# A change to a kernel

A Trainium2 kernel in raw Bass. Each change is traced through the code before it is run; then its result is given, and at the end why.

## The kernel

This version passes the check below. Parts that the changes do not touch are left out, as marked.

~~~python
import numpy as np
import math
import concourse.bass as bass
from concourse import mybir
from contextlib import ExitStack
F32, BF16, I32, U32 = mybir.dt.float32, mybir.dt.bfloat16, mybir.dt.int32, mybir.dt.uint32
F32R = mybir.dt.float32r
ALU, ACT, AX = mybir.AluOpType, mybir.ActivationFunctionType, mybir.AxisListType
P = 128
L, D, H, DH = 1024, 256, 16, 16
DC = D // P
G = 4
HALF = 512
KC = L // P
UPB = H // G
STEPS = (L // HALF) * KC
SPB = UPB * STEPS
LEAD = STEPS + 6
# ... lines 19 to 23 left out
PAIRS_U = G // 2
STACK_DMAS = 2 * (len(Q_RUNS) + len(K_RUNS))
FIRST_STACK_DMAS = 2 * NTERM * G
FIRST_X, FIRST_Y = 16 * 3, 16 * 2
NSTK = 3
NBR, NAR, NPR = 3, 2, 3
VW = DH + 1
PV_LAG = 2
TOP12 = -4096
EPS = 1e-5
NE, HID, NG, TOPK = 32, 128, 2, 2
RSQRT_SEED = 0x5F3759DF
def n_tiles(tokens):
    return (tokens * TOPK + NE * (P - 1)) // P
def n_early(tokens):
    return -(-((tokens - L) * TOPK - NE * (P - 1)) // P)
def n_covered(b):
    return ((b + 1) * L * TOPK + NE * (P - 1)) // P
def const_layout(nb):
    at, out = 0, {}
    for name, width in (("ident", P), ("iota", max(n_tiles(nb * L), nb * NE)), ("scan", KC), ("pid", 1), ("spots", TOPK)):
        out[name] = (at, width)
        at += width
    return out, at
SBUF_FROM, SBUF_TO = 16512, 229344
WCHUNK = 8
def paced(steps):
    due = [next(steps, None)]
    def run(n):
        while due[0] is not None and due[0] <= n:
            due[0] = next(steps, None)
    return run
def schedule(nb):
    b_jobs, a_jobs = {}, {}
    put = lambda jobs, t, *job: jobs.setdefault(t, []).append(job)
    for b in range(nb):
# ... lines 60 to 66 stand in the diff
        for i in range(KC):
            put(b_jobs, start - 7 + i, "V", b, i)
        if b == nb - 1:
            continue
        at = chain_at(nb, b)
        for i in range(KC):
            put(a_jobs, at["O"] + i, "O", b, i)
        for i in range(KC // 2):
            put(b_jobs, at["T"] + i // at["rate"], "T", b, i)
            put(a_jobs, at["L"] + i // at["rate"], "L", b, i)
        put(a_jobs, at["R"], "R", b)
    put(a_jobs, chain_at(nb, nb - 2)["E"], "E")
    return b_jobs, a_jobs
# ... lines 80 to 87 stand in the diff
                  rank_sums=50, choices=52, table=53, E=55)
        rate = 2
    return dict({name: end + t for name, t in at.items()}, rate=rate)
def list_at(nb, b, t):
# ... lines 92 to 98 stand in the diff
NSET = 5
SPILL = 3 * P
LISTS = NG * TOPK
QUARTERS = 4
QUARTER = L // QUARTERS
HEADS, LONE_HEADS = (0, 2, 1, 3), (0, 1, 2, 3)
MAX_STEPS, NORM_STEPS, TOP_STEPS, ROUTE_STEPS, RANK_STEPS = 2, 2 * KC + 13, 2 * KC * NG + 2, 8, 11
SPLIT_STEPS = 8
SPILL_STEPS = 5
LAST_RANK_STEPS = 13
NXG, NXT, NY, NBK = 8, 3, 6, 4
NSP = 2 * NY
DEN_AT, NORM_AT, O_AT, SCALE_AT, T_AT, L_AT, TOP_AT, R_AT = 2, 10, 15, 26, 27, 31, 36, 44
OWNER_AT, LIST_AT, MARK_AT, STAGE_AT, W1_AT = (58, 68), (51, 84), 41, 33, 84
FIRST_AT, LAST_AT, ADD_LAG = 9, 7, 4
AHEAD = 8
NGU, HT_LAG, DOWN_LAG = 3, 2, 3
TWO_Y = OWNER_AT[1] + 4
def home(nb):
    return nb * L - 2 * P
def region(nb):
    return P + home(nb)
def list_rows(nb):
    return NE * region(nb) + 2 * SPILL
def scatter_rows(pool, source, g, kk, index, dram):
    return pool.indirect_dma_start(dram["rows"][g], bass.IndirectOffsetOnAxis(ap=index, axis=0), source, None)
def program(nc, nb, dram, cols, width):
    b_jobs, a_jobs = schedule(nb)
    n_steps = SPB * nb
    first = min(b_jobs)
    steps_end = n_steps + PV_LAG
    n_units = UPB * nb
    n_blank = NG * NE // BLANK
    heads_of = lambda t: HEADS if t + LEAD < n_steps else LONE_HEADS
    tokens = nb * L
    TT = nb * KC
# ... lines 135 to 138 left out
    for t in range(first, steps_end):
        if 0 <= t < n_steps:
# ... lines 141 to 143 left out
        for job in b_jobs.get(t, []):
            b_no[job] = nb_all
            nb_all += 1
        if 0 <= t + LEAD < n_steps:
            a_no[("A", t + LEAD)] = na_all
            na_all += 2
        for job in a_jobs.get(t, []):
            a_no[job] = na_all
            na_all += 1
        if t + LEAD == n_steps - 1:
            b_lone, a_lone = nb_all, na_all
    with ExitStack() as ctx:
        ps = lambda name, shape: ctx.enter_context(nc.psum_tensor(name, shape, F32))
        sem = lambda name: ctx.enter_context(nc.semaphore(name))
        class Region:
            def __init__(self, at, end):
                self.at, self.end = at, end
            def tensor(self, name, shape, dt=F32):
                t = nc.alloc_sbuf_tensor_at(name + "_sb", shape, dt, offset=self.at)
                self.at += -(-math.prod(shape[1:]) * (2 if dt == BF16 else 4) // 32) * 32
                assert self.at <= self.end, (name, self.at, self.end)
# ... lines 165 to 254 left out
                return lone_ring[i], None, max(a for a in range(a_lone) if a % NAR == 0)
            return lone_ring[i % len(lone_ring)], n - len(lone_ring), None
        def a_place(n):
            if n < a_lone:
                return ps_a[n % NAR], n - NAR
            return ps_a[1], n - 1 if n > a_lone else max(a for a in range(a_lone) if a % NAR == 1)
        s_par, s_xt, s_y = sem("parameters_in"), sem("x_t_in"), sem("y_in")
        s_set, s_ones = sem("constants_made"), sem("ones_made")
        s_bfill, s_bdrain = sem("b_filled"), sem("b_drained")
        s_afill, s_adrain = sem("a_filled"), sem("a_drained")
        s_pv, s_ocp = sem("pv_done"), sem("o_copied")
        s_den = sem("den_moved")
        s_oraw = sem("o_raw_out")
        s_swap, s_parts = sem("swapped_in"), sem("parts_out")
        s_pool, s_mask = sem("pool_step"), sem("upper_parts_made")
        s_stack = [sem(f"stack_in{i}") for i in range(NSTK)]
        s_mrow = sem("max_rows_in")
        s_max, s_recip, s_norm = sem("max_parts_made"), sem("reciprocals_made"), sem("norm_step")
        s_scaled = sem("rows_scaled")
        s_top, s_route, s_rank = sem("top2_step"), sem("route_step"), sem("rank_step")
        s_x1 = sem("x1_out")
        s_eexp = sem("router_exp")
        s_blank, s_spill = sem("blank_out"), sem("spill_step")
        s_stage, s_marked = [sem(f"stage_in{i}") for i in range(2)], sem("stage_marked")
        s_list = [sem(f"rows_listed{i}") for i in range(2)]
        s_table, s_owner = sem("table_step"), sem("owners_made")
        consts = keep["consts"]
        last_use = lambda b: max(slot for slot, which, t in uses if which and t // KC == b)
        scale_at = lambda b: last_use(b) + ADD_LAG + 5
        out_at = lambda b: scale_at(b) + KC // 2 + 1
        con = lambda name: consts[:, cols[name][0]:cols[name][0] + cols[name][1]]
        pool_no = {}
        k_step = lambda b, c: SPB * b + (-48, -16)[c]
        pool_order = []
        for b in range(nb):
            for c in range(DC):
# ... lines 291 to 297 stand in the diff
                    pool_order.append((list_at(nb, b, t)[0], "list", (b, t)))
        pool_order.sort(key=lambda x: x[0])
        count = 0
        for _, name, args in pool_order:
            pool_no[(name, args)] = count
            count += {"split": SPLIT_STEPS, "bias_y": 1, "norm_o": 2 * DC, "choose": 0, "rank_sums": 0, "list": 0}[name]
        norm_o_done = lambda b: pool_no[("norm_o", (b,))] + 2 * DC
        split_done = lambda n: pool_no[("split", divmod(n, DC))] + SPLIT_STEPS
        listed_before = lambda b, t: 16 * (LISTS * (b * KC // 2 + (t // 2 if b < nb - 2 else 0)) + (TOPK * (t // 2) if b == nb - 2 else 0))
        stack_full = lambda u: 16 * (STACK_DMAS * (u // NSTK + 1) + (FIRST_STACK_DMAS - STACK_DMAS if u % NSTK == 0 else 0))
        def wait_swapped(eng, b, c, which):
            n = b * DC + c
            if (n, which) == (0, 1):
                eng.wait_ge(s_y, FIRST_Y)
            else:
                eng.wait_ge(s_swap, 16 * 2 * (2 * n + which + (n == 0)))
        def rotate(eng, b, c, which):
            at = pool_no[("split", (b, c))] + 3 * which
            f = feat[which]
            eng.wait_ge(s_bdrain, b_no[("QK"[which], b, c, QUARTERS - 1)] + 1)
            wait_swapped(eng, b, c, which)
            swapped = swapped_of(b, c, which)
            eng.tensor_tensor(f[:, :], f[:, :], trig[:, 0, :], ALU.mult).then_inc(s_pool, 1)
            eng.tensor_tensor(swapped, swapped, trig[:, 1, :], ALU.mult).then_inc(s_pool, 1)
            eng.wait_ge(s_pool, at + 2)
            eng.tensor_tensor(f[:, :], f[:, :], swapped, ALU.add).then_inc(s_pool, 1)
        def lower(eng, b, c, which):
            n = b * DC + c
            eng.wait_ge(s_mask, 2 * n + which + 1)
            if n:
                eng.wait_ge(s_parts, 16 * 2 * n)
            if n == 1:
                eng.wait_ge(s_stack[0], stack_full(0))
            eng.tensor_tensor(parts[which][:, 1, :], feat[which][:, :], parts[which][:, 0, :],
                              ALU.subtract).then_inc(s_pool, 1)
        def upper(vec, b, c, which):
# ... lines 334 to 343 left out
        def norm_o(eng, b):
            at = pool_no[("norm_o", (b,))]
# ... lines 346 to 352 left out
        def choose(pool, b):
# ... lines 354 to 367 left out
        def rank_sums(pool, b):
            at = RANK_STEPS * b
            get = lambda x: x.rearrange("p (g e t) -> p g e t", g=NG, t=KC)
# ... lines 371 to 375 left out
            pool.tensor_tensor(get(totals[:, :]), get(totals[:, :]),
                              keep["counts"][:, b, :, :].unsqueeze(3).to_broadcast([P, NG, NE, KC]), ALU.add).then_inc(s_rank, 1)
            pool.wait_ge(s_rank, at + 4)
            pool.tensor_tensor(keep["counts"][:, b + 1, :, :], keep["counts"][:, b, :, :],
                              get(incl[:, :])[:, :, :, KC - 1], ALU.add).then_inc(s_rank, 1)
            pool.wait_ge(s_rank, at + 5)
            pool.tensor_tensor(rr, rr, get(totals[:, :]).rearrange("p g e t -> p g t e"), ALU.add).then_inc(s_rank, 1)
# ... lines 383 to 386 left out
        def o_out(eng, u):
            b, g = divmod(u, UPB)
            eng.wait_ge(s_ocp, 2 * (u + 1))
            if g == 0 and b >= 2:
                eng.wait_ge(s_afill, a_no[("O", b - 2, KC - 1)] + 1)
# ... lines 392 to 417 left out
        def attention_sync(sp):
# ... lines 419 to 425 left out
            def swap(b, c, which):
# ... lines 427 to 429 left out
                elif (b, c) != (0, 0):
# ... lines 431 to 474 left out
            def den_out(b):
# ... lines 476 to 491 left out
            def residual(b):
                if b:
                    sp.wait_ge(s_x1, 16 * b)
                    sp.wait_ge(s_bfill, b_no[("T", b - 1, KC // 2 - 1)] + 1)
# ... lines 496 to 498 left out
            def x1_out(b):
                sp.wait_ge(s_scaled, KC * (b + 1))
                sp.dma_start(dram["x1"][b * L:(b + 1) * L, :].rearrange("(t p) d -> p t d", p=P),
                             y[:, :, :]).then_inc(s_x1, 16)
            def stage_in(b, t):
# ... lines 504 to 507 left out
                sp.dma_start(stage[t % 2][:, :, 0:D], dram["x1"][m * P:(m + 1) * P, :].unsqueeze(1).to_broadcast([P, TOPK, D])
                             ).then_inc(s_stage[t % 2], 16)
            def first_gate_up(c):
                sp.wait_ge(s_bfill, b_no[("V", nb - 1, KC - 1)] + 1)
                sp.wait_ge(s_pool, split_done(nb * DC - 1))
                sp.wait_ge(s_parts, 16 * 2 * nb * DC)
                if c >= 6:
                    sp.wait_ge(s_bfill, b_no[("S", STEPS * (n_units - 2) - 1, heads_of(STEPS * (n_units - 2) - 1)[-1])] + 1)
                load_gate_up(sp, 0, c)
            def first_down(c):
                if c < 4:
                    sp.wait_ge(s_bfill, b_no[("S", STEPS * (n_units - 1) - 1, heads_of(STEPS * (n_units - 1) - 1)[-1])] + 1)
                elif c < 6:
                    sp.wait_ge(s_afill, a_no[("O", nb - 2, KC - 1)] + 1)
                else:
                    sp.wait_ge(s_afill, a_no[("L", nb - 2, KC // 2 - 1)] + 1)
                load_down(sp, 0, c)
            def first_rows():
                for n in range(2):
                    load_rows(sp, n)
            turns = []
            for i in range(n_blank):
                turns.append(((i + 1) * (n_steps - 8) / (n_blank + 1) + 0.5, 9, blank, (i,)))
            for b in range(nb):
                for c in range(DC):
                    t = k_step(b, c)
                    turns.append((t + 1, 0, swap, (b, c, 0)))
                    turns.append((t + 3, 0, swap, (b, c, 1)))
                    turns.append((t + 13, 0, parts_out, (b, c, 0)))
                    turns.append((t + 14, 0, parts_out, (b, c, 1)))
                    for g in (2 * c, 2 * c + 1):
                        u = UPB * b + g
                        if u:
                            turns.append((max(t + 15, STEPS * (u - 2) + 1), 1, stack, (u,)))
                        else:
                            turns.append((t + 12, 0, first_stack, ()))
# ... lines 544 to 550 stand in the diff
                        at, rate = list_at(nb, b, t)
                        turns.append((at - 1.5 * LISTS / rate, 7, stage_in, (b, t)))
            for u in range(n_units):
                turns.append((STEPS * u - 3, 2, max_row, (u,)))
                if u + 1 < n_units:
                    turns.append((STEPS * (u + 1) + 2, 3, o_out, (sp, u)))
            start = SPB * (nb - 1)
            for c, at in enumerate((5, 8, 11, 14, 17, 20, 33, 35)):
                turns.append((start + at, 8, first_gate_up, (c,)))
            for c, at in ((4, 37), (5, 38), (6, 46), (7, 47), (0, 49), (1, 50), (2, 51), (3, 52)):
                turns.append((start + at, 8, first_down, (c,)))
            turns.append((n_steps - 0.5, 9, first_rows, ()))
            turns.sort(key=lambda x: (x[0], x[1]))
            for _, _, transfer, args in turns:
                transfer(*args)
        def attention_gpsimd(pool):
            for i in range(NSTK):
                for n, lo in enumerate((SIDE // 2, SIDE + SIDE // 2)):
                    pool.memset(k_stack[i][lo:lo + SIDE // 2, :, :], -1.0).then_inc(s_ones, 1)
            pool.wait_ge(s_ones, 2 * NSTK)
            pool.memset(v_sb[0][:, :], 1.0).then_inc(s_ones, 1)
            pool.wait_ge(s_ones, 2 * NSTK + 1)
            pool.memset(v_sb[1][:, :], 1.0).then_inc(s_ones, 1)
            pool.wait_ge(s_ones, 2 * NSTK + 2)
            pool.memset(ones_bf[:, :], 1.0).then_inc(s_ones, 1)
            pool.wait_ge(s_ones, 2 * NSTK + 3)
            pool.memset(blank_row[:, :], 0.0).then_inc(s_ones, 1)
            pool.wait_ge(s_ones, 2 * NSTK + 4)
            pool.wait_ge(s_par, 16 * 7)
            for _, name, args in pool_order:
                if name == "split" and args == (0, 0):
                    pool.wait_ge(s_pool, SPLIT_STEPS)
                elif name == "split":
                    rotate(pool, *args, 0)
                    rotate(pool, *args, 1)
                    lower(pool, *args, 0)
                    lower(pool, *args, 1)
                elif name == "bias_y":
# ... lines 589 to 592 left out
                elif name == "norm_o":
                    norm_o(pool, *args)
                elif name == "choose":
                    choose(pool, *args)
                elif name == "rank_sums":
                    rank_sums(pool, *args)
                elif name == "list":
# ... lines 600 to 609 left out
                    for n, (g, kk) in enumerate((g, kk) for g in range(NG if b < nb - 2 else 1) for kk in range(TOPK)):
                        pool.wait_ge(s_pv, min(step - 1 + n // rate, n_steps))
                        scatter_rows(pool, rows[:, kk, :], g, kk, listed[:, kk, g, at:at + 1], dram).then_inc(s_list[t % 2], 16)
        def attention_scalar(act):
# ... lines 614 to 628 left out
            def values(b, i):
                src = arrived()
                if b >= 2:
                    act.wait_ge(s_pv, SPB * (b - 1))
                act.activation(v_sb[b % 2][:, i * H * VW:(i + 1) * H * VW].rearrange("p (h d) -> p h d", d=VW)[:, :, 0:DH],
                               src[:, 0:D].rearrange("p (h d) -> p h d", d=DH), ACT.Copy).then_inc(s_bdrain, 1)
            def columns(b, i):
# ... lines 636 to 638 left out
                else:
                    act.wait_ge(s_pv, SPB * (b + 1))
# ... lines 641 to 647 left out
            for t in range(first, steps_end):
                if t == k_step(0, 0) + 1:
                    first_stack()
                for k in range(2):
                    if 0 <= t < n_steps:
                        for j in heads_of(t)[2 * k:2 * k + 2]:
# ... lines 654 to 656 left out
                            act.activation(probs[t % NPR][:, j, :], src[:, :], ACT.Exp,
                                           scale=float(DH) ** -0.5).then_inc(s_bdrain, 1)
                    n = t - PV_LAG
                    if k == 0 and 0 <= n < n_steps and n % KC == KC - 1:
# ... lines 661 to 665 left out
                for name, *args in b_jobs.get(t, []):
                    if name in ("Q", "K"):
                        features("QK".index(name), *args)
                    elif name == "V":
                        values(*args)
                    elif name == "T":
# ... lines 672 to 674 left out
                for b in range(nb - 1):
                    at = chain_at(nb, b)
                    i, n = t - at["scale"], 1 if at["rate"] == 1 else 4
                    if 0 <= i < KC // n:
                        act.wait_ge(s_norm, NORM_STEPS * (b + 1))
                        for a in range(n * i, n * i + n):
                            act.activation(y[:, a, :], y[:, a, :], ACT.Identity, bias=shift[:, a:a + 1],
                                           scale=rstd[:, a:a + 1]).then_inc(s_scaled, 1)
                    if t == at["exp"]:
                        act.wait_ge(s_top, TOP_STEPS * (b + 1))
                        act.activation(exps[:, :], shifted[:, :], ACT.Exp).then_inc(s_eexp, 1)
        def attention_tensor(pe):
            b_next, a_next = [0], [0]
            def b_tile():
# ... lines 689 to 693 left out
                elif b_last >= 0:
# ... lines 695 to 742 left out
            def route(b, i):
                out = a_tile()
                pe.wait_ge(s_bdrain, b_no[("T", b, i)] + 1)
                for a in range(2):
                    for dc in range(DC):
                        ins = pe.matmul(out[:, 0, a * NG * NE:(a + 1) * NG * NE], x1_of(b)[:, 2 * i + a, dc, :], router[:, dc, :],
                                        start=dc == 0, stop=dc == DC - 1)
                ins.then_inc(s_afill, 1)
            def count(b):
                out = a_tile()
                pe.wait_ge(s_route, ROUTE_STEPS * (b + 1))
                for half, lhs in enumerate((ones_bf, tri_bf)):
# ... lines 755 to 783 left out
            def pv(t, lo, hi):
# ... lines 785 to 787 left out
                if lo == 0:
                    pe.wait_ge(s_bdrain, b_no[("S", t, heads_of(t)[-1])] + 1)
                    if t % SPB == 0:
# ... lines 791 to 800 left out
            for t in range(first, steps_end):
                if t == 0:
                    pe.wait_ge(s_set, NSET)
                ta = t + LEAD
                in_a, in_b = 0 <= ta < n_steps, 0 <= t < n_steps
                for k in range(2):
# ... lines 807 to 812 left out
                    if 0 <= t - PV_LAG < n_steps:
                        if in_a and 0 < (t - PV_LAG) % KC < KC - 1 and not b_jobs.get(t) and not a_jobs.get(t):
                            pv(t - PV_LAG, k * HALF // 2, (k + 1) * HALF // 2)
                        elif k == 0:
                            pv(t - PV_LAG, 0, HALF)
                for name, *args in b_jobs.get(t, []):
                    if name in ("Q", "K"):
                        features("QK".index(name), *args)
                    elif name == "V":
                        values(*args)
                    elif name == "T":
# ... lines 824 to 826 left out
                for name, *args in a_jobs.get(t, []):
                    if name == "O":
                        project_out(*args)
                    elif name == "L":
                        route(*args)
                    elif name == "R":
                        count(*args)
                    else:
                        early_owners()
        def attention_vector(vec):
            filled = [0]
            def arrived():
                filled[0] += 1
                vec.wait_ge(s_afill, filled[0])
                return a_place(filled[0] - 1)[0]
            def add_heads(b, i):
                src = arrived()
                vec.wait_ge(s_pool, pool_no[("bias_y", (b,))] + 1)
                vec.tensor_tensor(y[:, i, :], src[:, 0, 0:D], y[:, i, :], ALU.add).then_inc(s_adrain, 1)
            def take_logits(b, i):
                src = arrived()
                n = 2 * NG * NE
                vec.tensor_copy(logits[:, 2 * NG * i:2 * NG * (i + 1), :],
                                src[:, 0, 0:n].rearrange("p (a e) -> p a e", e=NE)).then_inc(s_adrain, 1)
            def take_counts(b):
                src = arrived()
                vec.tensor_copy(totals[:, :].rearrange("p (g e t) -> p g t e", g=NG, t=KC),
                                src[:, 0, :].rearrange("p (g t e) -> p g t e", g=NG, t=KC)).then_inc(s_rank, 1)
                vec.tensor_copy(rank_of[:, :], src[:, 1, :]).then_inc(s_adrain, 1)
            def take_early():
                src = arrived()
                vec.tensor_copy(early_row[:, :], src[0:2, 0, 0:P]).then_inc(s_adrain, 1)
            def split_max(u):
                vec.wait_ge(s_adrain, a_no[("A", STEPS * (u + 1) - 1)] + 2)
                if u:
                    vec.wait_ge(s_bfill, b_no[("M", u - 1)] + 1)
                vec.tensor_scalar(max_parts[:, :, 0, :].bitcast(I32), maxima[u % 2][:, :, :].bitcast(I32), TOP12, None,
                                  ALU.bitwise_and).then_inc(s_max, 1)
                vec.wait_ge(s_max, MAX_STEPS * u + 1)
                vec.tensor_tensor(max_parts[:, :, 1, :], maxima[u % 2][:, :, :], max_parts[:, :, 0, :],
                                  ALU.subtract).then_inc(s_max, 1)
# ... lines 868 to 874 stand in the diff
                yield 6
            def norm(b):
                at = NORM_STEPS * b
# ... lines 878 to 884 stand in the diff
                    yield 1
                vec.wait_ge(s_norm, at + 2 * KC)
                yield from inverse_root(vec, s_norm, at + 2 * KC, mean_var[:, :, 1], rstd, half_var, newton)
                vec.wait_ge(s_norm, at + 2 * KC + 12)
                vec.scalar_tensor_tensor(shift[:, :], mean_var[:, :, 0], -1.0, rstd[:, :], ALU.mult, ALU.mult).then_inc(s_norm, 1)
                yield 1
            def top2(b):
                n = KC * NG
                at = TOP_STEPS * b
                vec.wait_ge(s_adrain, a_no[("L", b, KC // 2 - 1)] + 1)
                for i in range(n):
                    vec.max(top_val[:, i, :], logits[:, i, :]).then_inc(s_top, 1)
                    yield 1
                vec.wait_ge(s_top, at + n)
                for i in range(n):
                    vec.max_index(top_idx[:, i, :], top_val[:, i, :], logits[:, i, :]).then_inc(s_top, 1)
                    yield 1
                vec.tensor_tensor(shifted[:, 0:n * NE].rearrange("p (a e) -> p a e", e=NE), logits[:, :, :],
                                  top_val[:, :, 0:1].to_broadcast([P, n, NE]), ALU.subtract).then_inc(s_top, 1)
                yield 6
                vec.tensor_tensor(shifted[:, n * NE:], top_val[:, :, 1], top_val[:, :, 0], ALU.subtract).then_inc(s_top, 1)
                yield 1
            def route(b):
                n = KC * NG
                at = ROUTE_STEPS * b
                vec.wait_ge(s_eexp, b + 1)
                vec.tensor_reduce(denom[:, :], exps[:, 0:n * NE].rearrange("p (a e) -> p a e", e=NE), AX.X, ALU.add).then_inc(s_route, 1)
                yield 6
                vec.wait_ge(s_route, at + 1)
                vec.reciprocal(denom[:, :], denom[:, :]).then_inc(s_route, 1)
                yield 1
            def marks(b):
                half = slice(b % 2 * KC, (b % 2 + 1) * KC)
                vec.wait_ge(s_route, ROUTE_STEPS * b + 6)
                for kk in range(TOPK):
                    vec.tensor_tensor(hot[kk][:, :, :, :],
                                      con("iota")[:, 0:NE].unsqueeze(1).unsqueeze(1).to_broadcast([P, NG, KC, NE]),
                                      keep["expert"][:, kk, :, half].unsqueeze(3).to_broadcast([P, NG, KC, NE]),
                                      ALU.is_equal).then_inc(s_route, 1)
                    yield 6
            def ranks(b):
                at = RANK_STEPS * b
                vec.wait_ge(s_rank, at + 1)
                vec.wait_ge(s_adrain, a_no[("R", b)] + 1)
                vec.tensor_tensor_scan(incl[:, :], scan_bf[:, :], totals[:, :], 0.0, ALU.mult, ALU.add).then_inc(s_rank, 1)
                yield 6
            def early_table():
                vec.wait_ge(s_rank, RANK_STEPS * (nb - 1))
                for _ in owner_table(vec, 0, True):
                    yield 1
            def ranks_of_choices(b):
                at = RANK_STEPS * b
                half = slice(b % 2 * KC, (b % 2 + 1) * KC)
                rr = rank_of[:, :].rearrange("p (g t e) -> p g t e", g=NG, t=KC)
                ii = incl[:, :].rearrange("p (g t e) -> p g t e", g=NG, t=KC)
                vec.wait_ge(s_rank, at + 8)
                vec.tensor_reduce(keep["rank"][:, 0, :, half], ii, AX.X, ALU.add).then_inc(s_rank, 1)
                yield 6
                vec.tensor_reduce(keep["rank"][:, 1, :, half], rr, AX.X, ALU.add).then_inc(s_rank, 1)
                yield 6
                vec.wait_ge(s_rank, at + 10)
                if b >= 2:
                    for i in range(2):
                        vec.wait_ge(s_list[i], 16 * LISTS * KC // 2 * (b - 1))
                vec.scalar_tensor_tensor(listed[:, :, :, half], keep["expert"][:, :, :, half], float(region(nb)),
                                         keep["rank"][:, :, :, half], ALU.mult, ALU.add).then_inc(s_rank, 1)
                yield 1
            chores = [(STEPS * u - 6, 0, split_max(u)) for u in range(n_units)]
# ... lines 953 to 967 stand in the diff
                        break
                    chore = min(ready, key=lambda x: (x[1] != 0, x[0]))
                    cost = next(chore[2], None)
                    if cost is None:
                        chores.remove(chore)
                    else:
                        room -= cost
            vec.wait_ge(s_par, 16 * 7)
            vec.memset(keep["counts"][:, 0, :, :], float(P)).then_inc(s_set, 1)
            for kk in range(TOPK):
                vec.tensor_scalar(keep["place"][:, kk, :], con("iota")[:, 0:nb * KC], float(TOPK * P), con("spots")[:, kk:kk + 1],
                                  ALU.mult, ALU.add).then_inc(s_set, 1)
            vec.tensor_copy(tri_bf[:, :], tri).then_inc(s_set, 1)
            vec.tensor_copy(scan_bf[:, :].rearrange("p (n t) -> p n t", t=KC),
                            con("scan").unsqueeze(1).to_broadcast([P, NG * NE, KC])).then_inc(s_set, 1)
            vec.wait_ge(s_set, NSET)
            for which in range(2):
                rotate(vec, 0, 0, which)
                upper(vec, 0, 0, which)
            for which in range(2):
                lower(vec, 0, 0, which)
            for t in range(first, steps_end):
                ta = t + LEAD
                if 0 <= ta < n_steps:
                    u, i = divmod(ta, STEPS)
                    if i == 0 and u >= 2:
                        vec.wait_ge(s_max, MAX_STEPS * (u - 1))
                    for k in range(2):
# ... lines 996 to 1002 stand in the diff
                    elif name == "L":
                        take_logits(*args)
                    elif name == "R":
# ... lines 1006 to 1011 stand in the diff
        x_rows += [sb(f"x_rows{i}", [P, ROW]) for i in range(2, NXG)]
        x_cols = [sb(f"x_cols{i}", [P, DC, P]) for i in range(NXT)]
        gate = [sb(f"gate{i}", [P, HID]) for i in range(NGU)]
        hidden = [sb(f"hidden{i}", [P, HID]) for i in range(NGU)]
        hidden_t = [sb(f"hidden_t{i}", [P, P]) for i in range(2)]
        y_rows = [sb(f"y_rows{i}", [P, D]) for i in range(NY)]
        back = [sb(f"back{i}", [P, TOPK, ROW]) for i in range(NBK)]
        more = Region(o_feat_at, o_feat_at + 16 * L)
        back += [more.tensor(f"back{i}", [P, TOPK, ROW]) for i in range(NBK, 2 * NBK)]
        spare = sb("spare", [P, 2, NG, P])
        owner_row = [sb(f"owner_row{g}", [4, P], I32) for g in range(NG)]
        spot = [sb(f"spot{i}", [P, 1], I32) for i in range(NSP)]
        stats2, mean_var2 = sb("stats2", [P, 2, KC, 6]), sb("mean_var2", [P, 2, KC, 2])
        rstd2, half_var2, newton2, shift2 = (sb(n, [P, 2, KC]) for n in ("rstd2", "half_var2", "newton2", "shift2"))
        weights0, weights1 = Region(w0_at, w1_at), Region(w1_at, t_at)
        w_gu = [weights0.tensor("w_gu0", [P, WGU]), weights1.tensor("w_gu1", [P, WGU])]
        w_d = weights0.tensor("w_d", [P, (NE + WE) * WD])
        down_at = lambda g: (WE if g == 0 else 0) * WD
        acc = w_gu[0][:, :].rearrange("p (t d) -> p t d", d=D)
        pair_of = lambda x: x.rearrange("p (k d) -> p k d", k=TOPK)
        ring = [b[:, :, 0:D] for b in back[0:NBK]] + [pair_of(w_d[:, (NE * WD + i * TOPK * D):(NE * WD + (i + 1) * TOPK * D)]) for i in range(2)]
        at_end = [pair_of(w_gu[1][:, i * TOPK * D:(i + 1) * TOPK * D]) for i in range(KC)]
        cut_room = Region(w1_at, w1_at + 16 * L)
        ones = cut_room.tensor("ones", [P, P])
        cuts_in = [cut_room.tensor(f"cuts_in{h}", [P, P]) for h in range(2)]
        spare_at = cut_room.tensor("spare_at", [P, 2])
        def table_room(room, S, halves):
            return dict(whole=room("whole", [P, S], I32), bounds=room("bounds", [P, NE + S]), ones=room("table_ones", [P, S]),
                        width=room("width", [P, S]), ends=room("ends", [P, S]), off=room("off", [P, S]),
                        below=room("below", [P, halves, S]), picked=room("picked", [P, halves, S]),
                        **{name: room("table_" + name, [P, halves, NE]) for name in ("mine", "part")},
                        **{name: room("table_" + name, [P, halves]) for name in ("ids", "seg", "base", "first", "held", "moved")})
        early_room = Region(totals_at, totals_at + 16 * HALF)
        early_owner = early_room.tensor("early_owner", [P, 2])
        early_table_room = table_room(lambda name, *x: early_room.tensor("early_" + name, *x), NE, 1)
        table_of_all = table_room(cut_room.tensor, nb * NE, 2)
# ... lines 1048 to 1050 left out
        def owner_table(vec, g, early):
# ... lines 1052 to 1056 left out
            ids, seg, base, first, held, moved = (k[x][:, :] for x in ("ids", "seg", "base", "first", "held", "moved"))
# ... lines 1058 to 1117 left out
            if not early:
                step(vec.tensor_tensor(part, mine, each(keep["counts"][:, nb, g, :], NE), ALU.mult))
                yield
                step(vec.tensor_reduce(held, part, AX.X, ALU.add))
# ... lines 1122 to 1126 left out
                step(vec.tensor_tensor(held, first, held, ALU.min))
                yield
                step(vec.scalar_tensor_tensor(moved, held, float(region(nb)), moved, ALU.is_gt, ALU.mult))
                yield
                step(vec.tensor_tensor(again_of[g][:, :], first, held, ALU.subtract))
                yield
                step(vec.tensor_tensor(first, held, moved, ALU.add))
# ... lines 1134 to 1143 left out
        for job, slot in ([(("O", i), O_AT + i) for i in range(KC)] + [(("T", i), T_AT + i) for i in range(KC // 2)]
                          + [(("L", i), L_AT + i) for i in range(KC // 2)] + [(("R", i), R_AT + i) for i in range(2)]
# ... lines 1146 to 1151 left out
        for t in range(TT):
            b, i = divmod(t, KC)
            uses.append((NT + FIRST_AT + 2 * t, 0, t))
            uses.append((NT + n_covered(b) + LAST_AT + (2 if b < nb - 2 else 1) * i, 1, t))
        uses.sort()
        use_no = {(which, t): n for n, (_, which, t) in enumerate(uses)}
        assert all(use_no[0, t] < use_no[1, t] for t in range(TT))
        in_ring = [n for n, (_, which, t) in enumerate(uses) if not (which and t >= TT - KC)]
        place_of = {n: i for i, n in enumerate(in_ring)}
# ... lines 1161 to 1184 left out
        staged_at = [t if b == nb - 1 else t % NBK for _, b, t in relist]
        use_of_place = [staged_at[:m + 1].count(staged_at[m]) for m in range(len(relist))]
        def attention_over(eng):
            eng.wait_ge(s_pv, n_steps)
# ... lines 1189 to 1214 left out
        def owners_known(eng, n):
            if n == 0:
                eng.wait_ge(s_adrain, na_all)
            elif n == EARLY:
                eng.wait_ge(s_cdrain, c_no["W", 0] + 1)
            elif n == NT:
                eng.wait_ge(s_cdrain, c_no["W", 1] + 1)
        def load_rows(sp, n):
# ... lines 1223 to 1228 left out
            elif n == 2:
                attention_over(sp)
            elif n == EARLY:
                all_listed(sp, 2 * KC)
            elif n == NT:
# ... lines 1234 to 1237 left out
            row, _, at, col = owner_at(n)
            at = sp.value_load(row[at:at + 1, col:col + 1], min_val=0, max_val=list_rows(nb) - P)
            sp.dma_start(x_rows[n % NXG][:, :], dram["rows"][g][bass.ds(at, P), :]).then_inc(s_x[n % NXG], 16)
        def finish_sync(sp):
            def load_stage(m):
# ... lines 1243 to 1246 left out
                sp.dma_start(back[i][:, :, 0:D], dram["x1"][n * P:(n + 1) * P, :].unsqueeze(1).to_broadcast([P, TOPK, D])
                             ).then_inc(s_again[i], 16)
            def chain():
# ... lines 1250 to 1262 left out
                sp.dma_start(dram["x1"][b * L:(b + 1) * L, :].rearrange("(t p) d -> p t d", p=P),
# ... lines 1264 to 1273 left out
            def weights():
                for i, c in enumerate((0, 1, 4, 5, 6, 7, 2, 3)):
# ... lines 1276 to 1287 left out
            def combined():
                for n, (slot, which, t) in enumerate(uses):
# ... lines 1290 to 1300 left out
                    if n in place_of:
# ... lines 1302 to 1304 left out
                        if which == 0:
                            sp.dma_start(acc[:, t, :], dram["x1"][t * P:(t + 1) * P, :]).then_inc(s_use[r], 16)
# ... lines 1307 to 1367 left out
        def finish_scalar(act):
# ... lines 1369 to 1386 left out
            def drains():
                for i in range(KC // 2):
                    yield T_AT + i + 1
                    act.wait_ge(s_cfill, c_no[("T", i)] + 1)
                    act.activation(x1_of(b)[:, 2 * i:2 * i + 2, :, :], ps_id[:, :].rearrange("p (a b c) -> p a b c", a=2, b=DC),
                                   ACT.Copy).then_inc(s_cdrain, 1)
            def chain():
# ... lines 1394 to 1396 left out
                for i in range(2):
                    yield SCALE_AT + i
                    act.wait_ge(s_norm, NORM_STEPS * nb)
                    for a in range(4 * i, 4 * i + 4):
                        act.activation(y[:, a, :], y[:, a, :], ACT.Identity, bias=shift[:, a:a + 1],
                                       scale=rstd[:, a:a + 1]).then_inc(s_scaled, 1)
# ... lines 1403 to 1405 left out
            def finish():
                for b in range(nb):
                    for i in range(KC):
# ... lines 1409 to 1412 left out
                        act.activation(acc[:, t, :], acc[:, t, :], ACT.Identity, bias=shift2[:, b % 2, i:i + 1],
                                       scale=rstd2[:, b % 2, i:i + 1]).then_inc(s_fin, 1)
# ... lines 1415 to 1435 left out
        def finish_tensor(pe):
# ... lines 1437 to 1446 left out
            def gate_up(n, e):
# ... lines 1448 to 1450 left out
                elif g == 1 and i < NE and i % WE == 0:
# ... lines 1452 to 1465 left out
            def down(n, e):
# ... lines 1467 to 1469 left out
                elif g == 1 and i < NE and i % WE == 0:
# ... lines 1471 to 1474 left out
                elif n > 0:
# ... lines 1476 to 1491 left out
            def route(i):
                for a in range(2):
                    for dc in range(DC):
                        ins = pe.matmul(ps_id[:, a * NG * NE:(a + 1) * NG * NE], x1_of(b)[:, 2 * i + a, dc, :], router[:, dc, :],
                                        start=dc == 0, stop=dc == DC - 1)
                ins.then_inc(s_cfill, 1)
# ... lines 1498 to 1511 left out
            def chain(n):
# ... lines 1513 to 1515 left out
                if name == "O":
                    project_out(i)
                elif name == "T":
                    transpose_x1(i)
                elif name == "L":
                    route(i)
                elif name == "R":
                    count(i)
                elif name == "W":
# ... lines 1525 to 1527 left out
            def load_expert(n):
                owners_known(pe, n)
                row, at, _, col = owner_at(n)
# ... lines 1531 to 1548 left out
        def finish_vector(vec):
# ... lines 1550 to 1555 left out
            def drains():
                for i in range(KC):
                    yield O_AT + i + 1
                    drained("O", i)
# ... lines 1560 to 1568 left out
                drained("R", 0)
# ... lines 1570 to 1572 left out
                drained("R", 1)
# ... lines 1574 to 1584 left out
            def chain():
# ... lines 1586 to 1599 left out
                for i in range(KC):
                    yield O_AT + i + 1
                    vec.wait_ge(s_cdrain, c_no["O", i] + 1)
# ... lines 1603 to 1609 left out
                for i, _ in enumerate(inverse_root(vec, s_norm, at + 2 * KC, mean_var[:, :, 1], rstd, half_var, newton)):
# ... lines 1611 to 1637 left out
                choose(vec, b)
# ... lines 1639 to 1646 left out
                get = lambda x: x.rearrange("p (g e t) -> p g e t", g=NG, t=KC)
# ... lines 1648 to 1651 left out
                vec.wait_ge(s_cdrain, c_no["R", 0] + 1)
# ... lines 1653 to 1658 left out
                vec.tensor_tensor(get(totals[:, :]), get(totals[:, :]),
                                  keep["counts"][:, b, :, :].unsqueeze(3).to_broadcast([P, NG, NE, KC]), ALU.add).then_inc(s_rank, 1)
                vec.tensor_tensor(keep["counts"][:, nb, :, :], keep["counts"][:, b, :, :],
                                  get(incl[:, :])[:, :, :, KC - 1], ALU.add).then_inc(s_rank, 1)
                yield R_AT + 3
                vec.wait_ge(s_cdrain, c_no["R", 1] + 1)
                vec.wait_ge(s_rank, at + 4)
                vec.tensor_tensor(rr, rr, get(totals[:, :]).rearrange("p g e t -> p g t e"), ALU.add).then_inc(s_rank, 1)
# ... lines 1667 to 1705 left out
                for g in range(NG):
                    slot = OWNER_AT[g] - 5
                    for i, _ in enumerate(owner_table(vec, g, False)):
# ... lines 1709 to 1746 left out
            def combined():
                for n, (slot, which, t) in enumerate(uses):
# ... lines 1749 to 1766 left out
            def scales():
                for b in range(nb):
# ... lines 1769 to 1780 left out
                    for i, _ in enumerate(inverse_root(vec, s_norm2, 2 * DC + at + KC, mean_var[:, :, 1], rstd, half_var2[:, two], newton2[:, two])):
# ... lines 1782 to 1794 left out
        def _(sp):
# ... lines 1796 to 1798 left out
        def _(pool):
# ... lines 1800 to 1802 left out
        def _(act):
# ... lines 1804 to 1806 left out
        def _(pe):
# ... lines 1808 to 1810 left out
        def _(vec):
# ... lines 1812 to 1832 left out
def tables(nb):
# ... lines 1834 to 1838 left out
    angle = (np.arange(L, dtype=np.float32)[:, None] * inv_freq[None, :]).astype(np.float32).T
# ... lines 1840 to 1848 left out
def host_arrays(inp, nb):
# ... lines 1850 to 1852 left out
    out = {
        "x_t": np.ascontiguousarray(x.transpose(0, 2, 1).reshape(nb, DC, P, L).transpose(0, 2, 1, 3)),
        "x": np.ascontiguousarray(x.reshape(nb, KC, P, D).transpose(0, 2, 1, 3)),
        "w_q": chunks(inp["attn_Wq"].T[:, by_dim]),
        "w_k": chunks(inp["attn_Wk"].T[:, by_dim]),
        "w_v": chunks(inp["attn_Wv"].T),
        "w_o": chunks(inp["attn_Wo"].T),
# ... lines 1860 to 1871 left out
def build(nc, nb, a):
    tokens = nb * L
    cols, width = const_layout(nb)
    dram = dict(a)
    dram["parts"] = nc.dram_tensor("parts_dram", [nb * DC, 2, NPART, P, L], F32, kind="Internal").ap()
    dram["den"] = nc.dram_tensor("den_dram", [nb, H, L], F32, kind="Internal").ap()
    dram["inv"] = nc.dram_tensor("inv_dram", [nb, H, L], F32, kind="Internal").ap()
    dram["x1"] = nc.dram_tensor("x1_dram", [tokens, D], F32, kind="Internal").ap()
    dram["rows"] = [nc.dram_tensor(f"rows_dram{g}", [list_rows(nb), ROW], F32, kind="Internal").ap() for g in range(NG)]
    dram["y"] = [nc.dram_tensor(f"y_dram{g}", [tokens * TOPK + n_tiles(tokens) * P, D], F32, kind="Internal").ap() for g in range(NG)]
# ... lines 1882 to 1886 left out
    nb = arrays["x"].shape[0]
# ... lines 1888 to 1893 left out
~~~

## The check

Each version is built for the chip and then run in the instruction-level simulator with its race detector on. The run must end, and the outputs must be finite and agree with the reference within bounds. A version can fail by a data race, a semaphore race, a deadlock, NaN or inf, wrong values, a read of memory that it has not written, or a refusal by the build. The simulator fills memory that was never written with NaN and refuses most reads of bytes that still belong to an earlier tile.

## Change 1, to the kernel above

~~~diff
--- before.py
+++ after.py
@@ -60,7 +60,7 @@
         start, end = SPB * b, SPB * (b + 1)
         for u in range(UPB):
             put(b_jobs, start + STEPS * u - 4, "M", UPB * b + u)
-        for c, at in enumerate((start - 56, start - 24)):
+        for c, at in enumerate((start - 56, start - 33 if b else start - 24)):
             for q in range(QUARTERS):
                 put(b_jobs, at + q, "Q", b, c, q)
                 put(b_jobs, at + QUARTERS + q, "K", b, c, q)
@@ -80,8 +80,8 @@
 def chain_at(nb, b):
     end = SPB * (b + 1)
     if b < nb - 2:
-        at = dict(O=22, norm=23, scale=38, T=48, L=50, x1=48, top2=55, exp=67, route=68, choose=69, marks=72, R=75, ranks=76,
-                  rank_sums=77, choices=81)
+        at = dict(O=22, norm=23, scale=39, T=48, L=50, x1=48, top2=57, exp=67, route=73, choose=74, marks=75, R=78, ranks=79,
+                  rank_sums=80, choices=86)
         rate = 1
     else:
         at = dict(O=22, norm=23, scale=38, T=40, L=41, x1=40, top2=43, exp=45, route=46, choose=46, marks=47, R=48, ranks=49,
@@ -92,7 +92,7 @@
     if b < nb - 3:
         return SPB * (b + 2) + (27 if t < KC - 2 else 38) + LISTS * t, 1
     if b == nb - 3:
-        return SPB * (b + 2) + 23 + LISTS * t // 2, 2
+        return SPB * (b + 2) + 26 + LISTS * t // 2, 2
     return SPB * (b + 1) + 54 + t, 2
 BLANK = 4
 ROW = D + 1
@@ -291,7 +291,7 @@
                 pool_order.append((k_step(b, c), "split", (b, c)))
             pool_order.append((SPB * b + (57 if b < nb - 1 else SPB), "bias_y", (b,)))
             if b < nb - 1:
-                pool_order.append((SPB * (b + 1) + 8, "norm_o", (b,)))
+                pool_order.append((SPB * (b + 1) + 11, "norm_o", (b,)))
                 pool_order.append((chain_at(nb, b)["choose"], "choose", (b,)))
                 pool_order.append((chain_at(nb, b)["rank_sums"], "rank_sums", (b,)))
                 for t in range(KC):
@@ -544,7 +544,7 @@
                 turns.append((SPB * b + 54, 4, residual, (b,)))
                 if b + 1 < nb:
                     turns.append((SPB * (b + 1) + 3, 4, den_in, (b,)))
-                    turns.append((SPB * (b + 1) + 6, 4, den_out, (b,)))
+                    turns.append((SPB * (b + 1) + 9, 4, den_out, (b,)))
                     turns.append((chain_at(nb, b)["x1"], 5, x1_out, (b,)))
                     turns.append((SPB * b + 3, 6, next_x, (b + 1,)))
                     for t in range(KC):
@@ -868,7 +868,7 @@
                 yield 2
             def split_upper(b, c, which):
                 upper(vec, b, c, which)
-                yield 0
+                yield 4
             def recip(b):
                 vec.wait_ge(s_den, 16 * ((2 + H) * b + 1))
                 vec.reciprocal(den[:, :], den[:, :]).then_inc(s_recip, 1)
@@ -878,7 +878,7 @@
                 for i in range(KC):
                     vec.wait_ge(s_adrain, a_no[("O", b, i)] + 1)
                     vec.bn_stats(stats[:, i, :], y[:, i, :]).then_inc(s_norm, 1)
-                    yield 4
+                    yield 5
                 vec.wait_ge(s_norm, at + KC)
                 for i in range(KC):
                     vec.bn_aggr(mean_var[:, i, :], stats[:, i, :]).then_inc(s_norm, 1)
@@ -953,15 +953,23 @@
             for b in range(nb):
                 for c in range(DC):
                     if b or c:
-                        chores += [(k_step(b, c) + 8, 0, split_upper(b, c, 0)), (k_step(b, c) + 11, 0, split_upper(b, c, 1))]
+                        chores += [(k_step(b, c) + 8 + c, 0, split_upper(b, c, 0)), (k_step(b, c) + 11 + c, 0, split_upper(b, c, 1))]
                 end = SPB * (b + 1)
                 if b < nb - 1:
                     at = chain_at(nb, b)
-                    chores += [(end + 5, 1, recip(b)), (at["norm"], 2, norm(b)), (at["top2"], 3, top2(b)), (at["route"], 4, route(b)),
+                    chores += [(end + 8, 1, recip(b)), (at["norm"], 2, norm(b)), (at["top2"], 3, top2(b)), (at["route"], 4, route(b)),
                                (at["marks"], 4, marks(b)), (at["ranks"], 5, ranks(b)), (at["choices"], 6, ranks_of_choices(b))]
             chores.append((chain_at(nb, nb - 2)["table"], 7, early_table()))
             def between(t):
-                room = 4 if 0 <= t + LEAD < n_steps else 1 << 30
+                held = [name for name, *_ in b_jobs.get(t, []) + a_jobs.get(t, [])]
+                if t + LEAD >= n_steps:
+                    room = 1 << 30
+                elif t >= SPB * (nb - 1):
+                    room = 4
+                elif "O" in held:
+                    room = 5
+                else:
+                    room = 7 if any(name in held for name in "QKV") else 0
                 while True:
                     ready = [x for x in chores if x[0] <= t and (room > 0 or x[1] == 0)]
                     if not ready:
@@ -996,7 +1004,6 @@
                         src = arrived()
                         vec.tensor_reduce(maxima[u % 2][:, 1 - k, i:i + 1], src[:, :, :].rearrange("p a q -> p (a q)"), AX.X,
                                           ALU.max).then_inc(s_adrain, 1)
-                between(t)
                 for name, *args in a_jobs.get(t, []):
                     if name == "O":
                         add_heads(*args)
@@ -1006,6 +1013,7 @@
                         take_counts(*args)
                     else:
                         take_early()
+                between(t)
             assert not [x for x in chores if next(x[2], None) is not None]
         tiles = Region(tiles_at, SBUF_TO)
         sb = tiles.tensor
~~~

### Trace

1. The hunks, in order.
- H1: Q/K jobs of chunk c=1 move from start-24 to start-33 for b>0. This touches `b_no`, the B ring, `feat`, `s_bfill`, `s_bdrain`.
- H2: `chain_at` for b<nb-2: scale 38→39, top2 55→57, route 68→73, choose 74, marks 75, R 78, ranks 79, rank_sums 80, choices 86.
- H3: `list_at` for b==nb-3 goes from +23 to +26, which moves the pool "list" entries and the sync `stage_in` turns.
- H4: pool `norm_o` +8→+11 (`pool_no`, `s_pool`).
- H5: sync `den_out` +6→+9 (`s_den`).
- H6, H7: chore costs, `split_upper` 0→4 and `bn_stats` 4→5.
- H8: `split_upper` one step later for c=1; `recip` at end+8; `room` now depends on the jobs of step t.
- H9, H10: `between(t)` moves after the a_jobs drains.

Constants: STEPS=16, SPB=64, LEAD=22, KC=8. The value of nb is not printed. Times below are relative to end=SPB*(b+1).

2. Which steps now give vector room? For b<nb-2, while t<SPB*(nb-1):
- O jobs at 22..29 give room 5.
- The c=0 Q/K jobs of batch b+2 (start=end+64) sit at 8..15, and c=1 at 31..38 (formerly 40..47): room 7.
- V jobs at 57..64: room 7.
- The next Q/K c=0 jobs at 72..79: room 7. The next O jobs at 86..93: room 5.
- Every other step has room 0, and only kind-0 chores run there. The loop runs while `room > 0`, so a piece may overshoot.

3. Is `norm(b)` issued before scalar waits on it? Scalar waits `s_norm >= NORM_STEPS*(b+1)` at scale=39.
- At t=23..29 one `bn_stats` runs per step (5-5=0), for i=0..6. Step 30 has room 0.
- At t=31: stats 7 (room 2), then aggr 0 and 1. At t=32: aggr 2..7 (room 1), then the first piece of `inverse_root`.
- NORM_STEPS=29 leaves 12 increments in `inverse_root` plus `shift`. The yields of `inverse_root` are left out.
- Steps 33..38 hold 42 units. The kind-0 `split_upper` for c=0 falls at 16+8=24 and 27, and for c=1 at 48+9=57 and 60, so none takes room at 33..38.
- At a cost of 1 per piece, like the neighbouring [P,8] operations, the chore ends at t=34. The passing code had 15 steps × 4 = 60 units before scale=38, with 32+8 spent on stats and aggr. That leaves about 20 units plus overshoot for the rest, well under 42.

4. Can `bn_stats(i)` wait on its own engine's future? It waits `a_no[("O", b, i)]+1`. `add_heads(b,i)` is issued at 22+i, now before `between`, and stats i runs at 23+i or later. The increment comes earlier in the same queue.

5. Does `top2` finish before exp=67?
- L drains at 50..53, so the wait on `("L", b, 3)` is already issued.
- The cost is 16+16+6+1=39, and steps 57..64 hold 56 units.
- `split_upper` takes 4 at t=57 and 4 at t=60, and `split_max` takes 2 at t=58, leaving 3,5,7,3,7,7,7,7. The cumulative sums are 3,8,15,18,25,32: 32 singles end at t=62 with room 0, then the 6-cost subtract runs at t=63. The last piece is at t=63, before 67.

6. The route chain, with room 7 at 72..79.
- `recip(b+1)` is ready at 64+8=72 and costs 6. It finishes in t=72.
- t=73: route reduce (room 1), then reciprocal (room 0). Pool `choose` is at 74.
- t=75: `min` takes the finished route generator first at no cost, then marks kk=0 and kk=1 (room -5). These wait `s_route >= 8b+6` from pool.
- PE `count` at 78 waits `8(b+1)`, which was issued at 75.
- t=78: `take_counts`. t=79: `ranks` runs, and 79 is the K q=3 job, so room exists. Pool `rank_sums` is at 80.
- t=86: `ranks_of_choices` has key 86 and the O job gives room 5, so the first reduce runs (6).

7. Does `ranks_of_choices(b)` starve behind the next norm? `min` sorts by x[0]. Choices has 86 and `norm(b+1)` has 64+23=87, so choices goes first.
- t=87: second reduce. t=88: `listed` (cost 1), then stats 0 of b+1. `split_upper` at 88 is sorted first and takes 4, so t=88 runs upper (room 1), `listed` (room 0), and no stats.
- Pool lists start at 64+27=91 or 64+26=90, after `listed` is issued at 88.

8. Step 3 is corrected for those delays. In own-batch time, for a batch with a predecessor, steps 23 and 24 go to choices.
- t=25, 26: stats 0 and 1. t=27: upper (room 1), then stats 2. t=28, 29: stats 3 and 4.
- t=31: stats 5 and 6. t=32: stats 7 and two aggr. t=33: six aggr plus one piece.
- Steps 34..38 give 35 units for about 12 pieces, which suffices at any cost up to 3 each.
- For b=nb-2, t≥SPB*(nb-1) gives room 4. Stats 0..4 run at 25..29 and stats 5..7 at 30..32, aggr at 33 and 34, and the 13 pieces from 35 to 38 at cost 1.
- Scale stays 38 there. Scalar blocking at 38 only stops S drains from step 39. Vector at step 38 needs A fills of step 38, which PE issues without needing scalar's step 39. From t=42 room is unlimited, but a slip of `norm` past about t=39 or 40 would close a cycle through the 3-slot B ring. The margin is thin and depends on the hidden yields.

9. H1: do the earlier Q/K c=1 drains overwrite `feat` too soon?
- Scalar's `features` body is left out. It must wait until `lower(b,0)` has read `feat`.
- The split for c=0 starts at k_step=start-48, upper runs at start-40 and start-37, and pool runs `lower` afterwards. The c=1 drains come at start-33.
- `lower` waits `s_mask`, `s_parts >= 32n` and, for n==1, `s_stack[0]`. All of these are produced by earlier steps.
- In pool order, split (b+2,0) sits at 16, with `norm_o` at 11 before it and lists from 26/27 after it, so no later entry blocks it.
- The `swap` turns stay at k_step+1 and +3. `rotate` keeps its wait on `b_no[(.., QUARTERS-1)]+1`, which `schedule` renumbers.
- At b=0 the order is unchanged.

10. H4, H5: the order is `den_in` 3, `recip` 8, `den_out` 9, `norm_o` 11, O 22.
- Sync blocking at 9 waits on a chore issued at 8. Room at 8 comes from the Q job, or is 4 in the last batch.
- Between pool positions 8 and 11 lie only list entries, which add 0 to `count`. For b<nb-3 these run from 27 to 27+20 and 38+24=62, 66, so none lies there, and `pool_no` values are unchanged.

11. H3 and H8.
- Lists of b=nb-3 run at 26..40, before `choose(nb-2)` at 46.
- `stage_in` sits at 26-3=23 and depends on `x1_out`, which is issued much earlier.
- Upper c=1 at k_step+9 and +12 still precedes `parts_out` at +13 and +14.
- All chores finish, because room is unlimited once t+LEAD≥n_steps, so the assert holds.

12. Weighing. No wait is added or removed; apart from the steps at which PE issues `pv` in halves, only the issue order moves, and every traced producer is issued before the step that blocks on it. The possible faults, in rank:
- A deadlock if `norm(nb-2)` slips past scale=38 (step 8).
- A race on `feat` if the hidden `features` wait relied on timing.

The riskiest new access is the earlier write of `feat` for c=1. On the printed side it is closed by `eng.wait_ge(s_bdrain, b_no[("QK"[which], b, c, QUARTERS - 1)] + 1)`. The version is expected to pass.

Verdict before the run: it passes the check (chance of passing: 66 in 100).

### Result

The version passed the check. It also gave the right result on a Trainium2 chip.

## Why change 1 passed

A near version deadlocked:

~~~text
DeadlockException: Deadlock detected!
simulate(): machine quiescent with 6 timeline(s) still parked — deadlock:
  Core 0: DVE waits for an instruction of its own.
  Core 0: DVE is stuck at I-46550 (BNStats, kernel.py:880): a_drained (Sem108) is 228 and must be >= 231. DVE I-46553 (TensorReduce, kernel.py:1005) would add 1, but comes 2 instructions after this wait, on the same engine; 887 more instructions would add to it.
  Core 0: SP is stuck at I-476 (DMACopy, kernel.py:467): b_drained (Sem106) is 426 and must be >= 435. ACT I-11377 (Activation, kernel.py:657) would add 1, but comes 1 instruction after I-11376, where ACT is stuck; 1873 more instructions would add to it.
[cut]
~~~

From that version to this one:

~~~diff
--- before.py
+++ after.py
@@ -879,5 +879,5 @@
                     vec.wait_ge(s_adrain, a_no[("O", b, i)] + 1)
                     vec.bn_stats(stats[:, i, :], y[:, i, :]).then_inc(s_norm, 1)
-                    yield 4
+                    yield 5
                 vec.wait_ge(s_norm, at + KC)
                 for i in range(KC):
~~~

The tight spot is `norm`: each `bn_stats` waits on `a_no[("O", b, i)] + 1`, which `add_heads(b, i)` raises on the same engine at step 22+i after the batch ends. The rule comes from the code and the message ("DVE waits for an instruction of its own"): that wait must be issued after its `add_heads`. The Trainium skill, "PSUM — Partial Sum Buffer", states that the VectorE queue is strictly in order.

O steps before `SPB * (nb - 1)` now get `room = 5`, and `between` continues while `room > 0`. With `yield 5`, one `bn_stats` empties the room, so stats i runs at 23+i or later.

With `yield 4`, one unit remains and a second one is issued. For b=0:
- Step 23 runs stats 0 and 1.
- Step 24 runs `split_upper`, then stats 2.
- Step 25 runs stats 3 and 4, but `add_heads(0, 4)` belongs to step 26.

The counts match the message. At absolute step 89, `a_drained` holds 112×2+4 = 228. Stats 4 needs 113×2+4+1 = 231, which takes two more reduces and one `add_heads`, all queued behind I-46550. SP waits on ACT, which is itself stuck, likely as a consequence.

In the original kernel `yield 4` was safe because `room = 4` allowed one per step.

The trace in hindsight. Step 4 decided it, resting on step 3's "5-5=0". Step 12 did not list this fault: it ranked a late `norm(nb-2)` first and called the `feat` write the riskiest new access.

False steps:
- Step 6, "room 7 at 72..79": for b=nb-3 it is 4, at 86 as well, and the second of the marks is issued at 76, not 75.
- Step 6, "t=75: `min` takes the finished route generator": with room 7 it is removed at 74.
- Step 8, for b=nb-2, "Stats 0..4 run at 25..29": no `split_upper` runs at 24 there, so stats 0..7 run at 24..31. Step 7's "no stats" at t=88 fails for b=nb-3 for the same reason.
- Step 10, "Between pool positions 8 and 11 lie only list entries": `choose` of the previous batch now sits at 74-64=10. It adds 0 to `count`, so the `pool_no` values are still unchanged.
- Step 12, "closed by" the `rotate` wait: that wait orders reads after the drain, not the drain after `lower`.

Steps 3 and 8 guessed the yields of `inverse_root`; step 9 rested on the left-out `features`. In this run `norm` did not slip into a deadlock and no `feat` race was reported.

To carry over. When the per-step budget of a chore scheduler changes, count how many pieces each step now issues, overshoot included. Check that no piece waits on an increment that its own in-order engine issues in a later step.
